# The declaration of all semaphore groups in the GNN stack kernel, rewritten from a generic namespace helper into explicit classes

A Trainium2 kernel in raw Bass, reviewed for correctness before it was run.

## The reference

~~~python
import numpy as np
import jax
import jax.numpy as jnp
def _softmax(x, axis=-1):
    return jax.nn.softmax(x, axis=axis)
def _gelu(x):
    return jax.nn.gelu(x, approximate=True)
def _silu(x):
    return jax.nn.silu(x)
def _sigmoid(x):
    return jax.nn.sigmoid(x)
def _layernorm(x, axis=-1, eps=1e-05):
    m = jnp.mean(x, axis=axis, keepdims=True)
    v = jnp.var(x, axis=axis, keepdims=True)
    return (x - m) / jnp.sqrt(v + eps)
def _scatter_add(tgt, idx, src, axis=0):
    return tgt.at[idx].add(src)
def _segment_sum(src, seg, n):
    return jax.ops.segment_sum(src, seg, n)
kernel_name = 'mk_gnn_preln_d4_gnn_r8_09637a'
def setup_inputs(seed: int=0):
    np.random.seed(seed)
    _w = jnp.asarray
    def _rec_inputs():
        import jax
        import jax.numpy as jnp
        _gk = jax.random.key(seed)
        x = -0.0001126 + 1 * jax.random.normal(jax.random.fold_in(_gk, 1), (1250, 768), jnp.float32)
        src = jax.random.randint(jax.random.fold_in(_gk, 2), (20000,), 0, 1250, jnp.int32)
        dst = jnp.minimum((1250 * jax.random.uniform(jax.random.fold_in(_gk, 3), (20000,)) ** 2.0).astype(jnp.int32), 9999)
        _o = jnp.argsort(dst, stable=True)
        src = src[_o]
        dst = dst[_o]
        edge_type_34 = jax.random.randint(jax.random.fold_in(_gk, 12), (20000,), 0, 34, jnp.int32)
        return (x, src, dst, edge_type_34)
    x, src, dst, edge_type_34 = _rec_inputs()
    def _L0_gnn_setup():
        import jax, jax.numpy as jnp
        import numpy as np
        N_NODES = 1250
        D = 768
        N_EDGES = 20000
        def gcn_conv(x, W, b, src, dst, n_nodes):
            h = x @ W
            deg = jax.ops.segment_sum(jnp.ones_like(dst, dtype=h.dtype), dst, num_segments=n_nodes)
            dinv = jnp.where(deg > 0, jax.lax.rsqrt(deg), 0.0)
            norm = dinv[src] * dinv[dst]
            msgs = h[src] * norm[:, None]
            out = jax.ops.segment_sum(msgs, dst, num_segments=n_nodes)
            return out + b
        def add_self_loops(edge_index, n_nodes):
            loop = jnp.arange(n_nodes, dtype=edge_index.dtype)
            src = jnp.concatenate([edge_index[0], loop])
            dst = jnp.concatenate([edge_index[1], loop])
            return (src, dst)
        key = jax.random.key(seed)
        k1, k2, k3, k4 = jax.random.split(key, 4)
        x = jax.random.normal(k1, (N_NODES, D), dtype=jnp.float32)
        edge_index = jax.random.randint(k2, (2, N_EDGES), 0, N_NODES, dtype=jnp.int32)
        glorot = float(np.sqrt(6.0 / (D + D)))
        W1 = jax.random.uniform(k3, (D, D), jnp.float32, -glorot, glorot)
        W2 = jax.random.uniform(k4, (D, D), jnp.float32, -glorot, glorot)
        b1 = jnp.zeros((D,), jnp.float32)
        b2 = jnp.zeros((D,), jnp.float32)
        return {'x': x, 'W1': W1, 'b1': b1, 'W2': W2, 'b2': b2, 'edge_index': edge_index}
    _L0_gnn_all = _L0_gnn_setup()
    _L0_gnn_in = {k: v for k, v in _L0_gnn_all.items() if k in ('W1', 'b1', 'W2', 'b2')}
    del _L0_gnn_all
    def _L1_gnn_setup():
        import jax, jax.numpy as jnp
        import numpy as np
        N_NODES = 1250
        N_EDGES = 12500
        N_REL = 34
        DIM = 768
        def _graph_encoder(x, edge_index, edge_type, W_rel, W_root, b_rgcn, W_gcn, b_gcn):
            n = x.shape[0]
            src, dst = (edge_index[0], edge_index[1])
            ones = jnp.ones((src.shape[0],), dtype=x.dtype)
            seg = edge_type * n + dst
            agg = jax.ops.segment_sum(x[src], seg, num_segments=N_REL * n)
            cnt = jax.ops.segment_sum(ones, seg, num_segments=N_REL * n)
            mean = agg.reshape(N_REL, n, -1) / jnp.maximum(cnt, 1.0).reshape(N_REL, n, 1)
            h1 = jnp.einsum('rni,rio->no', mean, W_rel) + x @ W_root + b_rgcn
            xw = h1 @ W_gcn
            deg = jax.ops.segment_sum(ones, dst, num_segments=n) + 1.0
            dinv = jax.lax.rsqrt(deg)
            norm = dinv[src] * dinv[dst]
            out = jax.ops.segment_sum(xw[src] * norm[:, None], dst, num_segments=n)
            out = out + xw * (dinv * dinv)[:, None]
            return out + b_gcn
        key = jax.random.key(seed)
        ks = jax.random.split(key, 6)
        scale = 1.0 / np.sqrt(DIM)
        x = jax.random.normal(ks[0], (N_NODES, DIM), dtype=jnp.float32)
        edge_index = jax.random.randint(ks[1], (2, N_EDGES), 0, N_NODES, dtype=jnp.int32)
        edge_type = jax.random.randint(ks[2], (N_EDGES,), 0, N_REL, dtype=jnp.int32)
        W_rel = jax.random.normal(ks[3], (N_REL, DIM, DIM), dtype=jnp.float32) * scale
        W_root = jax.random.normal(ks[4], (DIM, DIM), dtype=jnp.float32) * scale
        b_rgcn = jnp.zeros((DIM,), dtype=jnp.float32)
        W_gcn = jax.random.normal(ks[5], (DIM, DIM), dtype=jnp.float32) * scale
        b_gcn = jnp.zeros((DIM,), dtype=jnp.float32)
        return {'x': x, 'edge_index': edge_index, 'edge_type': edge_type, 'W_rel': W_rel, 'W_root': W_root, 'b_rgcn': b_rgcn, 'W_gcn': W_gcn, 'b_gcn': b_gcn}
    _L1_gnn_all = _L1_gnn_setup()
    _L1_gnn_in = {k: v for k, v in _L1_gnn_all.items() if k in ('W_rel', 'W_root', 'b_rgcn', 'W_gcn', 'b_gcn')}
    del _L1_gnn_all
    def _L2_gnn_setup():
        import jax, jax.numpy as jnp
        import numpy as np
        N_NODES = 1250
        N_EDGES = 12500
        DIM = 768
        NEG_SLOPE = 0.2
        def gat_conv(x, src, dst, W, att_src, att_dst, bias, num_nodes):
            h = x @ W
            a_s = h @ att_src
            a_d = h @ att_dst
            e = jax.nn.leaky_relu(a_s[src] + a_d[dst], NEG_SLOPE)
            m = jax.ops.segment_max(e, dst, num_segments=num_nodes)
            e = jnp.exp(e - m[dst])
            denom = jax.ops.segment_sum(e, dst, num_segments=num_nodes)
            alpha = e / denom[dst]
            msg = alpha[:, None] * h[src]
            out = jax.ops.segment_sum(msg, dst, num_segments=num_nodes)
            return out + bias
        key = jax.random.key(seed)
        ks = jax.random.split(key, 12)
        s = 1.0 / np.sqrt(DIM)
        inp = {'x': jax.random.normal(ks[0], (N_NODES, DIM), dtype=jnp.float32), 'edge_index': jax.random.randint(ks[1], (2, N_EDGES), 0, N_NODES, dtype=jnp.int64), 'W1': jax.random.normal(ks[2], (DIM, DIM), dtype=jnp.float32) * s, 'att_src1': jax.random.normal(ks[3], (DIM,), dtype=jnp.float32) * s, 'att_dst1': jax.random.normal(ks[4], (DIM,), dtype=jnp.float32) * s, 'b1': jnp.zeros((DIM,), dtype=jnp.float32), 'W2': jax.random.normal(ks[5], (DIM, DIM), dtype=jnp.float32) * s, 'att_src2': jax.random.normal(ks[6], (DIM,), dtype=jnp.float32) * s, 'att_dst2': jax.random.normal(ks[7], (DIM,), dtype=jnp.float32) * s, 'b2': jnp.zeros((DIM,), dtype=jnp.float32)}
        return inp
    _L2_gnn_all = _L2_gnn_setup()
    _L2_gnn_in = {k: v for k, v in _L2_gnn_all.items() if k in ('W1', 'att_src1', 'att_dst1', 'b1', 'W2', 'att_src2', 'att_dst2', 'b2')}
    del _L2_gnn_all
    def _L3_gnn_setup():
        import jax, jax.numpy as jnp
        import numpy as np
        N_NODES = 1250
        key = jax.random.key(seed)
        k1, k2, k3 = jax.random.split(key, 3)
        x = jax.random.normal(k1, (N_NODES, 768), dtype=jnp.float32)
        edge_index = jax.random.randint(k2, (2, 12500), 0, N_NODES, dtype=jnp.int32)
        W = jax.random.normal(k3, (768, 768), dtype=jnp.float32) * (1.0 / np.sqrt(768))
        b = jnp.zeros((768,), dtype=jnp.float32)
        return {'x': x, 'edge_index': edge_index, 'W': W, 'b': b}
    _L3_gnn_all = _L3_gnn_setup()
    _L3_gnn_in = {k: v for k, v in _L3_gnn_all.items() if k in ('W', 'b')}
    del _L3_gnn_all
    return {'x': x, 'src': src, 'dst': dst, 'edge_type_34': edge_type_34, 'L0_gnn_W1': _L0_gnn_in['W1'], 'L0_gnn_b1': _L0_gnn_in['b1'], 'L0_gnn_W2': _L0_gnn_in['W2'], 'L0_gnn_b2': _L0_gnn_in['b2'], 'L1_gnn_W_rel': _L1_gnn_in['W_rel'], 'L1_gnn_W_root': _L1_gnn_in['W_root'], 'L1_gnn_b_rgcn': _L1_gnn_in['b_rgcn'], 'L1_gnn_W_gcn': _L1_gnn_in['W_gcn'], 'L1_gnn_b_gcn': _L1_gnn_in['b_gcn'], 'L2_gnn_W1': _L2_gnn_in['W1'], 'L2_gnn_att_src1': _L2_gnn_in['att_src1'], 'L2_gnn_att_dst1': _L2_gnn_in['att_dst1'], 'L2_gnn_b1': _L2_gnn_in['b1'], 'L2_gnn_W2': _L2_gnn_in['W2'], 'L2_gnn_att_src2': _L2_gnn_in['att_src2'], 'L2_gnn_att_dst2': _L2_gnn_in['att_dst2'], 'L2_gnn_b2': _L2_gnn_in['b2'], 'L3_gnn_W': _L3_gnn_in['W'], 'L3_gnn_b': _L3_gnn_in['b']}
def reference(x, src, dst, edge_type_34, L0_gnn_W1, L0_gnn_b1, L0_gnn_W2, L0_gnn_b2, L1_gnn_W_rel, L1_gnn_W_root, L1_gnn_b_rgcn, L1_gnn_W_gcn, L1_gnn_b_gcn, L2_gnn_W1, L2_gnn_att_src1, L2_gnn_att_dst1, L2_gnn_b1, L2_gnn_W2, L2_gnn_att_src2, L2_gnn_att_dst2, L2_gnn_b2, L3_gnn_W, L3_gnn_b):
    import jax
    import jax.numpy as jnp
    def _L0_gnn_ref(x, W1, b1, W2, b2, edge_index):
        import jax, jax.numpy as jnp
        import numpy as np
        N_NODES = 1250
        D = 768
        N_EDGES = 20000
        def gcn_conv(x, W, b, src, dst, n_nodes):
            h = x @ W
            deg = jax.ops.segment_sum(jnp.ones_like(dst, dtype=h.dtype), dst, num_segments=n_nodes)
            dinv = jnp.where(deg > 0, jax.lax.rsqrt(deg), 0.0)
            norm = dinv[src] * dinv[dst]
            msgs = h[src] * norm[:, None]
            out = jax.ops.segment_sum(msgs, dst, num_segments=n_nodes)
            return out + b
        def add_self_loops(edge_index, n_nodes):
            loop = jnp.arange(n_nodes, dtype=edge_index.dtype)
            src = jnp.concatenate([edge_index[0], loop])
            dst = jnp.concatenate([edge_index[1], loop])
            return (src, dst)
        n = x.shape[0]
        src, dst = add_self_loops(edge_index, n)
        h = gcn_conv(x, W1, b1, src, dst, n)
        h = jax.nn.relu(h)
        out = gcn_conv(h, W2, b2, src, dst, n)
        return out
    def _L1_gnn_ref(x, edge_index, edge_type, W_rel, W_root, b_rgcn, W_gcn, b_gcn):
        import jax, jax.numpy as jnp
        import numpy as np
        N_NODES = 1250
        N_EDGES = 12500
        N_REL = 34
        DIM = 768
        def _graph_encoder(x, edge_index, edge_type, W_rel, W_root, b_rgcn, W_gcn, b_gcn):
            n = x.shape[0]
            src, dst = (edge_index[0], edge_index[1])
            ones = jnp.ones((src.shape[0],), dtype=x.dtype)
            seg = edge_type * n + dst
            agg = jax.ops.segment_sum(x[src], seg, num_segments=N_REL * n)
            cnt = jax.ops.segment_sum(ones, seg, num_segments=N_REL * n)
            mean = agg.reshape(N_REL, n, -1) / jnp.maximum(cnt, 1.0).reshape(N_REL, n, 1)
            h1 = jnp.einsum('rni,rio->no', mean, W_rel) + x @ W_root + b_rgcn
            xw = h1 @ W_gcn
            deg = jax.ops.segment_sum(ones, dst, num_segments=n) + 1.0
            dinv = jax.lax.rsqrt(deg)
            norm = dinv[src] * dinv[dst]
            out = jax.ops.segment_sum(xw[src] * norm[:, None], dst, num_segments=n)
            out = out + xw * (dinv * dinv)[:, None]
            return out + b_gcn
        return _graph_encoder(x, edge_index, edge_type, W_rel, W_root, b_rgcn, W_gcn, b_gcn)
    def _L2_gnn_ref(x, edge_index, W1, att_src1, att_dst1, b1, W2, att_src2, att_dst2, b2):
        import jax, jax.numpy as jnp
        import numpy as np
        N_NODES = 1250
        N_EDGES = 12500
        DIM = 768
        NEG_SLOPE = 0.2
        def gat_conv(x, src, dst, W, att_src, att_dst, bias, num_nodes):
            h = x @ W
            a_s = h @ att_src
            a_d = h @ att_dst
            e = jax.nn.leaky_relu(a_s[src] + a_d[dst], NEG_SLOPE)
            m = jax.ops.segment_max(e, dst, num_segments=num_nodes)
            e = jnp.exp(e - m[dst])
            denom = jax.ops.segment_sum(e, dst, num_segments=num_nodes)
            alpha = e / denom[dst]
            msg = alpha[:, None] * h[src]
            out = jax.ops.segment_sum(msg, dst, num_segments=num_nodes)
            return out + bias
        n = x.shape[0]
        loops = jnp.arange(n, dtype=edge_index.dtype)
        src = jnp.concatenate([edge_index[0], loops])
        dst = jnp.concatenate([edge_index[1], loops])
        h = gat_conv(x, src, dst, W1, att_src1, att_dst1, b1, n)
        h = jax.nn.relu(h)
        out = gat_conv(h, src, dst, W2, att_src2, att_dst2, b2, n)
        return out
    def _L3_gnn_ref(x, edge_index, W, b):
        import jax, jax.numpy as jnp
        import numpy as np
        N_NODES = 1250
        n = x.shape[0]
        loops = jnp.arange(n, dtype=edge_index.dtype)
        row = jnp.concatenate([edge_index[0], loops])
        col = jnp.concatenate([edge_index[1], loops])
        ones = jnp.ones(row.shape[0], dtype=x.dtype)
        deg = jax.ops.segment_sum(ones, col, num_segments=n)
        dinv = jnp.where(deg > 0, jax.lax.rsqrt(deg), 0.0)
        norm = dinv[row] * dinv[col]
        h = x @ W
        msg = h[row] * norm[:, None]
        out = jax.ops.segment_sum(msg, col, num_segments=n) + b
        return out
    edge_index = jnp.stack([src, dst])
    h = jnp.maximum(_layernorm(x, axis=-1), 0.0)
    x = x + _L0_gnn_ref(h, L0_gnn_W1, L0_gnn_b1, L0_gnn_W2, L0_gnn_b2, edge_index)
    h = jnp.maximum(_layernorm(x, axis=-1), 0.0)
    x = x + _L1_gnn_ref(h, edge_index, edge_type_34, L1_gnn_W_rel, L1_gnn_W_root, L1_gnn_b_rgcn, L1_gnn_W_gcn, L1_gnn_b_gcn)
    h = jnp.maximum(_layernorm(x, axis=-1), 0.0)
    x = x + _L2_gnn_ref(h, edge_index, L2_gnn_W1, L2_gnn_att_src1, L2_gnn_att_dst1, L2_gnn_b1, L2_gnn_W2, L2_gnn_att_src2, L2_gnn_att_dst2, L2_gnn_b2)
    h = jnp.maximum(_layernorm(x, axis=-1), 0.0)
    x = x + _L3_gnn_ref(h, edge_index, L3_gnn_W, L3_gnn_b)
    return x
_drawn_inputs = setup_inputs
def setup_inputs(seed=0):
    import zlib
    import numpy as np
    out = dict(_drawn_inputs(seed))
    spreads = {'L0_gnn_b1': (0.0, 0.1),
     'L0_gnn_b2': (0.0, 0.1),
     'L1_gnn_b_rgcn': (0.0, 0.1),
     'L1_gnn_b_gcn': (0.0, 0.1),
     'L2_gnn_b1': (0.0, 0.1),
     'L2_gnn_b2': (0.0, 0.1),
     'L3_gnn_b': (0.0, 0.1)}
    factors = {'L2_gnn_att_src1': 7.931,
     'L2_gnn_att_dst1': 41.899,
     'L2_gnn_att_src2': 8.0,
     'L2_gnn_att_dst2': 64.0}
    for name, (base, spread) in spreads.items():
        noise = np.random.default_rng([zlib.crc32(name.encode()), seed]).standard_normal(out[name].shape)
        drawn = base * np.exp(spread * noise) if base else spread * noise
        out[name] = jnp.asarray(drawn.astype(out[name].dtype))
    for name, factor in factors.items():
        out[name] = (out[name] * factor).astype(out[name].dtype)
    return out
~~~

## The kernel before

This version passed the check below.

Parts that the change does not touch are left out, as marked.

~~~python
from contextlib import ExitStack
from types import SimpleNamespace
import concourse.bass as bass
from concourse import mybir
P = 128
F32 = mybir.dt.float32
F32R = mybir.dt.float32r
I32 = mybir.dt.int32
U16 = mybir.dt.uint16
BF16 = mybir.dt.bfloat16
ALU = mybir.AluOpType
ACT = mybir.ActivationFunctionType
AX = mybir.AxisListType
ds = bass.ds
FAR = 1.0e30
EPS = 1.0e-5
SLOPE = 0.2
QUAD = 4
def stage(sem, name, names):
    return SimpleNamespace(**{n: sem(f"{name}_{n}") for n in names.split()})
def gnn_stack(nc, A, out):
    x, src, dst, rel = A["x"], A["src"], A["dst"], A["edge_type_34"]
    N, D = x.shape
    E = src.shape[0]
    NR = A["L1_gnn_W_rel"].shape[0]
    KB = D // P
    KG = KB // 2
    HF = D // 2
    NT = -(-N // P)
    NP = NT * P
    EC = -(-E // P)
    ECP = -(-(EC + QUAD - 1) // QUAD) * QUAD
    EFULL = E // P
    ELAST = E - EFULL * P
    CH = NR + (E - 1) // P
    CH += CH % 2
    RC = CH + 1
    YROWS = ECP * P + P
    LASTROWS = N - (NT - 1) * P
    assert D % (2 * P) == 0 and NT % 2 == 0 and NR % 2 == 0 and KB == 6 and ELAST > 0
    x_state = nc.dram_tensor("x_state", (NP, D), F32).ap()
    h_table = nc.dram_tensor("h_table", (NP, D), F32).ap()
    records = nc.dram_tensor("records", (P * RC, 2), I32).ap()
    messages = nc.dram_tensor("messages", (YROWS, D), F32).ap()
    inv_table = nc.dram_tensor("inv_table", (NP * NR, 1), F32).ap()
    with ExitStack() as ctx:
        def sb(name, shape, dt):
            return ctx.enter_context(nc.sbuf_tensor(name, shape, dt))
        def sem(name):
            return ctx.enter_context(nc.semaphore(name))
        adj = sb("adj", [P, NT, NP], U16)
        h_act = sb("h_act", [P, NT, D], F32)
        xw = sb("xw", [P, 2, NT, D], F32R)
        w_a = sb("w_a", [P, 2, KB, D], F32R)
        w_raw = sb("w_raw", [P, KB, D], F32)
        agg_w = sb("agg_w", [P, 2, NT, P], F32R)
        h_t = sb("h_t", [P, 2, KB, P], F32R)
        rows = sb("rows", [P, 3, D], F32)
        bias = sb("bias", [P, D], F32)
        iota_n = sb("iota_n", [P, NP], U16)
        ident = sb("ident", [P, P], F32)
        ones = sb("ones", [P, P], F32)
        ident_bf = sb("ident_bf", [P, P], BF16)
        ones_r = sb("ones_r", [P, 2], F32R)
        consts = sb("consts", [P, 3], F32)
# ... lines 66 to 99 left out
        run_count = h_flat[:, 0:n_eq]
        eq_rel = raw_flat[:, 0:n_eq // 2].bitcast(BF16)
        eq_tile = h_flat[:, 0:NT * ECP].rearrange("p (t j) -> p t j", t=NT)
        eq_work = h_flat[:, NT * ECP:2 * NT * ECP].rearrange("p (t j) -> p t j", t=NT)
        ohw = P + NP + NR
        oh = h_flat[:, n_eq:n_eq + ohw].bitcast(BF16).rearrange("p (u n) -> p u n", u=2)
        adj_t = rows_flat[:, 0:NP]
        logit = [rows_flat[:, g * (NP // 2):(g + 1) * (NP // 2)].rearrange("p (s d) -> p s d", d=P) for g in range(2)]
        low_best = rows_flat[:, 0:NP]
        pen = rows_flat[:, NP:NP + NP // 2].bitcast(BF16).rearrange("p (u n) -> p u n", u=2)
        xtile = rows[:, 2, :]
        att_rows = [xtile, bias[:]]
        y_raw = [w_raw[:, 2 * b:2 * b + 2, :] for b in range(2)]
        agg_f = agg_w[:].bitcast(F32)
        self_hot = rows_flat[:, NP:NP + (NP + NR) // 2].bitcast(BF16)
        diag = rows_flat[:, NP:NP + 2 * P]
        agg_flat = agg_w[:].rearrange("p a s d -> p (a s d)")
        zero_rows = agg_flat.bitcast(F32)[:, 0:3 * D].rearrange("p (r d) -> p r d", d=D)
        stage_a = rows_flat[:, 0:3 * P].bitcast(I32).rearrange("p (a n) -> p a n", a=3)
        stage_b = rows_flat[0:32, 3 * P:6 * P].bitcast(I32).rearrange("p (a n) -> p a n", a=3)
        float_a = rows_flat[:, 6 * P:9 * P].rearrange("p (a n) -> p a n", a=3)
        float_b = rows_flat[0:32, 9 * P:12 * P].rearrange("p (a n) -> p a n", a=3)
        col_up = rows_flat[:, 12 * P:12 * P + ECP]
        col_down = rows_flat[:, 12 * P + ECP:12 * P + 2 * ECP]
        work0 = 54 * P
        work_i = h_flat[:, work0:work0 + ECP].bitcast(I32)
        work_f = h_flat[:, work0 + ECP:work0 + 2 * ECP]
        col_no = h_flat[:, work0 + 2 * ECP:work0 + 3 * ECP]
        before = h_flat[:, work0 + 3 * ECP:work0 + 3 * ECP + P]
        ps = ctx.enter_context(nc.psum_tensor("ps", [P, 8, 512], F32))
        ps_flat = ps[:].rearrange("p b n -> p (b n)")
        turn_bank = (0, 1, 6)
        def turn_out(k):
            return ps[:, turn_bank[k // 2], (k % 2) * P:(k % 2 + 1) * P]
        def turn_group(g):
            return ps[:, turn_bank[g], 0:2 * P]
        def acc_out(u):
            return ps[:, 2 + 2 * u:4 + 2 * u, 0:HF]
        def halves(ap):
            return ap.rearrange("p (h n) -> p h n", h=2)
        LIST = ["L0a", "L0b"] + ["rel"] * NR + ["root", "L1", "L2a", "L2b", "L3"]
        w_no = {n: LIST.index(n) for n in ("L0a", "L0b", "rel", "root", "L1", "L2a", "L2b", "L3")}
        w_land = [sem(f"w_land{h}") for h in range(2)]
        w_high = sem("w_high")
        w_low = sem("w_low")
        pre = stage(sem, "pre", "pads const zeros rows rows2 floats turned extremes extremes_turned best row tot prefix "
                                "tile_ctl rel_ctl eq_done filled recs rec_ready rec_copy chain")
        x_copy, x_zero, y_zero = sem("x_copy"), sem("x_zero"), sem("y_zero")
        rec_slot = [sem(f"rec_slot{k}") for k in range(4)]
        rec_back = sem("rec_back")
        inv_store = sem("inv_store")
        pool_turn, dve_turn, pe_turn = sem("pool_turn"), sem("dve_turn"), sem("pe_turn")
        C = stage(sem, "adj", "self_hot hot mm evac turned copied inv root dinv chain")
        LN = stage(sem, "ln0", "land stat root norm act chain")
        STAGES = ("L0a", "L0b", "L1", "L2a", "L2b", "L3")
        T_sems = vars(stage(sem, "t", "copied turned high low mm ohigh ofree"))
        T = {n: SimpleNamespace(**T_sems, first=i * NT, last=(i + 1) * NT) for i, n in enumerate(STAGES)}
        SUM, NORM = "bias xin xadd xout ", "stat root norm act chain "
        G = {"L0a": stage(sem, "gL0a", "bias norm act"),
             "L0b": stage(sem, "gL0b", SUM + NORM + "table"),
             "L1": stage(sem, "gL1", SUM + NORM),
             "L2a": stage(sem, "gL2a", "bias norm act chain"),
             "L2b": stage(sem, "gL2b", SUM + NORM),
             "L3": stage(sem, "gL3", SUM)}
        G_sems = vars(stage(sem, "g", "high low mm ofree"))
        for n in STAGES:
            vars(G[n]).update(G_sems, first=T[n].first, last=T[n].last)
        S = {n: stage(sem, "s" + n, "att_row pen best turned diag row z clip exp mask chain kept") for n in ("L2a", "L2b")}
        R = stage(sem, "rel", "addr got wgot wkept turned high low mm ybuf yout stored")
        y_store = [sem(f"y_store{u}") for u in range(2)]
        Q = stage(sem, "sum", "bias copied turned high low mm yhigh ylow ymm ofree")
        y_land = [sem(f"y_land{b}") for b in range(2)]
        block = ctx.enter_context(nc.Block())
        RESID = ("L0b", "L1", "L2b", "L3")
        BIAS = {"L0a": "L0_gnn_b1", "L0b": "L0_gnn_b2", "L1": "L1_gnn_b_gcn", "L2a": "L2_gnn_b1", "L2b": "L2_gnn_b2",
                "L3": "L3_gnn_b"}
        DENSE = {"L0a": "L0_gnn_W1", "L0b": "L0_gnn_W2", "root": "L1_gnn_W_root", "L1": "L1_gnn_W_gcn",
                 "L2a": "L2_gnn_W1", "L2b": "L2_gnn_W2", "L3": "L3_gnn_W"}
        QMAX = NT * (ECP // QUAD)
        BH = NT // 2
        def tile_pairs(eng, body):
            with eng.Fori(0, NT // 2 - 1) as i:
                for u in range(2):
                    body(2 * i + u, u, True, True)
            body(NT - 2, 0, True, False)
            body(NT - 1, 1, False, False)
        def bounds(eng, table, at, hi):
            return (eng.value_load(table[0:1, ds(at, 1)], min_val=0, max_val=hi),
                    eng.value_load(table[0:1, ds(at + 1, 1)], min_val=0, max_val=hi))
        def quads(eng, t):
            q0, q1 = bounds(eng, ctl_quad, t, QMAX)
            return q0, q1, eng.value_load(ctl_col[0:1, ds(t, 1)], min_val=0, max_val=EC - 1)
        def column(c0, q, q0, k, last=ECP - 1):
            return nc.s_assert_within(c0 + q * QUAD + k - q0 * QUAD, 0, last,
                                      skip_runtime_bounds_check_because="a tile's quads end within the padded columns")
        def tile_rows(ap, t):
            return ap[:, ds(t, 1), :].rearrange("p a d -> p (a d)")
        def score_row(t, which):
            return ps_flat[:, ds(t % 2 * (6 * 512) + which * 512, P)]
        @block.sync
        def _(sp):
            for a, v in enumerate((src, dst, rel)):
                sp.dma_start(stage_a[:, a, :], v[0:P * P].rearrange("(j i) -> j i", i=P)).then_inc(pre.rows, 16)
            sp.wait_ge(pre.pads, 1)
            for a, v in enumerate((src, dst, rel)):
                sp.dma_start(stage_b[0:EFULL - P, a, :], v[P * P:EFULL * P].rearrange("(j i) -> j i", i=P))\
                  .then_inc(pre.rows2, 16)
                sp.dma_start(stage_b[EFULL - P:EFULL - P + 1, a, 0:ELAST], v[EFULL * P:E].rearrange("(j i) -> j i", j=1))\
                  .then_inc(pre.rows2, 16)
            sp.dma_start(x_state[0:N, :], x).then_inc(x_copy, 16)
            sp.wait_ge(pre.zeros, 1)
            sp.dma_start(x_state[N:NP, :], zero_rows[0:NP - N, 0, :]).then_inc(x_zero, 16)
            at = E
            while at < ECP * P:
                n = min(ECP * P - at, 3 * 80)
                sp.dma_start(messages[at:at + n, :].rearrange("(p r) d -> p r d", r=3), zero_rows[0:n // 3, :, :])\
                  .then_inc(y_zero, 16)
                at += n
            sp.wait_ge(pre.filled, 1)
            sp.dma_start(records.rearrange("(p c) w -> p c w", p=P), rec_in[:]).then_inc(pre.recs, 16)
            def half_weights(h, w):
                sp.dma_start(w_raw[:, 3 * h:3 * h + 3, :], w[3 * h * P:3 * (h + 1) * P, :].rearrange("(k p) d -> p k d", p=P))\
# ... lines 222 to 226 left out
            def bias_row(name, signal, after, count):
                sp.wait_ge(after, count)
                sp.dma_start(bias[:], A[name].rearrange("(a d) -> a d", a=1).broadcast_to([P, D])).then_inc(signal, 16)
            def residual_tiles(n):
                g = G[n]
                def one(t, u, more, _):
                    sp.wait_ge(g.xout, 16 * t)
                    if n != "L3":
                        sp.wait_ge(g.norm, t)
                    sp.dma_start(xtile, x_state[ds(t * P, P), :]).then_inc(g.xin, 16)
                    sp.wait_ge(g.xadd, t + 1)
                    if n != "L3":
                        sp.dma_start(x_state[ds(t * P, P), :], xtile).then_inc(g.xout, 16)
                    elif more:
                        sp.dma_start(out[ds(t * P, P), :], xtile).then_inc(g.xout, 16)
                    else:
                        sp.dma_start(out[t * P:N, :], xtile[0:LASTROWS, :]).then_inc(g.xout, 16)
                    if n == "L0b":
                        sp.wait_ge(g.table, 16 * t)
                        sp.wait_ge(g.act, t + 1)
                        sp.dma_start(h_table[ds(t * P, P), :], tile_rows(h_act, t)).then_inc(g.table, 16)
                tile_pairs(sp, one)
                sp.wait_ge(g.xout, 16 * NT)
                if n == "L0b":
                    sp.wait_ge(g.table, 16 * NT)
            sp.wait_ge(pre.eq_done, 1)
            for h in range(2):
                half_weights(h, A[DENSE["L0a"]])
            sp.wait_ge(C.inv, NT)
            sp.dma_start(inv_table.rearrange("(t p r) a -> p t (r a)", p=P, r=NR), inv_cnt).then_inc(inv_store, 16)
            sp.wait_ge(x_copy, 16)
            sp.wait_ge(x_zero, 16)
            sp.wait_ge(y_zero, 16 * 2)
            sp.wait_ge(C.turned, NT)
            def first_norm(t, u, more, _):
                sp.wait_ge(LN.norm, t)
                sp.dma_start(xtile, x_state[ds(t * P, P), :]).then_inc(LN.land, 16)
            tile_pairs(sp, first_norm)
            sp.wait_ge(inv_store, 16)
# ... lines 266 to 271 left out
            with sp.Fori(1, NR) as r:
                for h in range(2):
                    sp.wait_ge(w_low, r * 2 + (w_no["rel"] * 2 - 1 + h))
                    sp.dma_start(w_raw[:, 3 * h:3 * h + 3, :],
                                 w_rel[ds(r, 1), 3 * h * P:3 * (h + 1) * P, :].rearrange("a (k p) d -> p (a k) d", p=P))\
                      .then_inc(w_land[h], 16)
            dense_weights(w_no["root"], A[DENSE["root"]])
            bias_row("L1_gnn_b_rgcn", Q.bias, G["L0b"].ofree, G["L0b"].last + 2)
            sp.wait_ge(w_low, 2 * (w_no["root"] + 1))
            sp.wait_ge(R.stored, 1)
            with sp.Fori(0, NT) as t:
                q0, q1, c0 = quads(sp, t)
                with sp.Fori(q0, q1) as q:
                    for b in range(2):
                        j = column(c0, q, q0, 2 * b, ECP - 2)
                        sp.wait_ge(Q.ylow, q * QUAD + 2 * b + 2)
                        sp.dma_start(y_raw[b], messages[ds(j * P, 2 * P), :].rearrange("(a p) d -> p a d", p=P))\
                          .then_inc(y_land[b], 16)
            sp.wait_ge(Q.ofree, NT + 2)
            for h in range(2):
                half_weights(h, A[DENSE["L1"]])
# ... lines 293 to 295 left out
            for n, last, nxt in (("L2a", "L1", "L2b"), ("L2b", "L2a", "L3")):
                sp.wait_ge(G[last].ofree, G[last].last + 2)
                if n == "L2a":
                    sp.wait_ge(G[last].norm, NT)
                for k, part in enumerate(("src", "dst")):
                    a = A[f"L2_gnn_att_{part}{1 if n == 'L2a' else 2}"]
                    sp.dma_start(att_rows[k], a.rearrange("(a d) -> a d", a=1).broadcast_to([P, D])).then_inc(S[n].att_row, 16)
                bias_row(BIAS[n], G[n].bias, T[n].ofree, T[n].last + 2)
                dense_weights(w_no[nxt], A[DENSE[nxt]])
                if n == "L2b":
                    sp.wait_ge(S[n].best, 2 * NT)
                    residual_tiles(n)
            bias_row(BIAS["L3"], G["L3"].bias, G["L2b"].ofree, G["L2b"].last + 2)
            sp.wait_ge(G["L2b"].norm, NT)
            residual_tiles("L3")
        @block.gpsimd
        def _(pool):
            pool.memset(stage_b, -1).then_inc(pre.pads, 1)
            pool.memset(agg_f, 0.0).then_inc(pre.zeros, 1)
            pool.memset(ident[:], 0.0).then_inc(pre.const, 1)
            pool.memset(before[:], 1.0).then_inc(pre.const, 1)
            pool.memset(ones[:], 1.0).then_inc(pre.const, 1)
            pool.memset(ones_r[:].bitcast(F32), 1.0).then_inc(pre.const, 1)
            pool.memset(consts[:, 0:1], EPS).then_inc(pre.const, 1)
            pool.memset(consts[:, 1:2], FAR).then_inc(pre.const, 1)
            pool.iota(consts[:, 2:3], pattern=[[1, 1]], base=CH, channel_multiplier=RC,
                      allow_small_or_imprecise_dtypes=True).then_inc(pre.const, 1)
            pool.iota(iota_n[:], pattern=[[1, NP]], base=0, channel_multiplier=0,
                      allow_small_or_imprecise_dtypes=True).then_inc(pre.const, 1)
            pool.iota(node_of[:], pattern=[[P, NT]], base=0, channel_multiplier=1,
                      allow_small_or_imprecise_dtypes=True).then_inc(pre.const, 1)
            pool.iota(col_no, pattern=[[1, ECP]], base=0, channel_multiplier=0,
                      allow_small_or_imprecise_dtypes=True).then_inc(pre.const, 1)
            pool.iota(col_up, pattern=[[1, ECP]], base=1, channel_multiplier=0,
                      allow_small_or_imprecise_dtypes=True).then_inc(pre.const, 1)
            pool.iota(col_down, pattern=[[-1, ECP]], base=ECP, channel_multiplier=0,
                      allow_small_or_imprecise_dtypes=True).then_inc(pre.const, 1)
            pool.memset(w_index[:], 0).then_inc(pre.const, 1)
            pool.wait_ge(pre.const, 13)
            pool.affine_select(out=ident[:], in_=ident[:], compare_op=ALU.not_equal, fill=1.0, base=0,
                               pattern=[[-1, P]], channel_multiplier=1).then_inc(pre.const, 1)
            pool.affine_select(out=before[:], in_=before[:], compare_op=ALU.is_gt, fill=0.0, base=0,
                               pattern=[[1, P]], channel_multiplier=-1).then_inc(pre.const, 1)
            pool.memset(rec_in[:, :, 0:1], 0).then_inc(pre.const, 1)
            pool.iota(rec_in[:, :, 1:2], pattern=[[0, RC], [1, 1]], base=ECP * P, channel_multiplier=1).then_inc(pre.const, 1)
            pool.iota(rec_out[:, :, 2:3], pattern=[[P, ECP], [1, 1]], base=0, channel_multiplier=1).then_inc(pre.const, 1)
            pool.wait_ge(pre.const, 18)
            pool.sem_inc(pre.filled, 1)
            pool.wait_ge(pre.recs, 16)
            pool.wait_ge(pre.rec_ready, 1)
            def put(j, k, turn):
                pool.wait_ge(rec_slot[k], 16 * turn)
                pool.sem_inc(pool_turn, 1)
                pool.tensor_copy(rec_stage[:, k, :], rec_out[:, ds(j, 1), :].rearrange("p a w -> p (a w)"))\
                    .then_inc(pre.rec_copy, 1)
                pool.wait_ge(pre.rec_copy, j + 1)
                pool.sem_inc(pool_turn, 1)
                pool.indirect_dma_start(out=records, out_offset=bass.IndirectOffsetOnAxis(rec_stage[:, k, 0:1], 0),
# ... lines 354 to 363 left out
            pool.wait_ge(rec_back, 16)
            pool.wait_ge(G["L0b"].table, 16 * NT)
            def gather(c, copied):
                pool.tensor_copy(gather_at[:], rec_in[:, ds(c, 1), 0:1].rearrange("p a w -> p (a w)")).then_inc(R.addr, 1)
                pool.tensor_copy(w_at[:], w_index[:, ds(c, 1)]).then_inc(R.addr, 1)
                pool.wait_ge(R.addr, copied)
                pool.sem_inc(pool_turn, 1)
                pool.indirect_dma_start(out=rows[:, 0, :], out_offset=None, in_=h_table,
                                        in_offset=bass.IndirectOffsetOnAxis(gather_at[:], 0)).then_inc(R.got, 16)
                pool.indirect_dma_start(out=w_got[:], out_offset=None, in_=inv_table,
                                        in_offset=bass.IndirectOffsetOnAxis(w_at[:], 0)).then_inc(R.wgot, 16)
            gather(0, 2)
            pairs = pool.value_load(ctl_half[0:1, 0:1], min_val=1, max_val=CH // 2)
            with pool.Fori(0, pairs) as i:
                for u in range(2):
                    c = 2 * i + u
                    pool.wait_ge(R.wgot, c * 16 + 16)
                    pool.sem_inc(pool_turn, 1)
                    pool.tensor_copy(w_edge[:, ds(c, 1)], w_got[:]).then_inc(R.wkept, 1)
                    pool.wait_ge(R.wkept, c + 1)
                    pool.sem_inc(pool_turn, 1)
                    pool.wait_ge(R.turned, KG * c + KG)
                    pool.sem_inc(pool_turn, 1)
                    gather(c + 1, 3 * c + 4)
                    pool.wait_ge(y_store[u], 16 * i)
                    pool.sem_inc(R.ybuf, 1)
                    pool.tensor_copy(scatter_at[:, u:u + 1], rec_in[:, ds(c, 1), 1:2].rearrange("p a w -> p (a w)"))\
                        .then_inc(R.addr, 1)
                    pool.wait_ge(R.addr, 3 * c + 5)
                    pool.sem_inc(pool_turn, 1)
                    pool.wait_ge(R.yout, c + 3)
                    pool.sem_inc(pool_turn, 1)
                    pool.indirect_dma_start(out=messages, out_offset=bass.IndirectOffsetOnAxis(scatter_at[:, u:u + 1], 0),
                                            in_=rows[:, 1 + u, :], in_offset=None).then_inc(y_store[u], 16)
            for s, n in ((y_store[0], 0), (y_store[1], 0), (R.got, 16), (R.wgot, 16)):
                pool.wait_ge(s, pairs * (32 if n else 16) + n)
# ... lines 400 to 402 left out
        def _(act):
# ... lines 404 to 409 left out
            def turn_high(s, t, busy):
                for g in range(KG):
                    act.wait_ge(s.turned, KG * t + (g + 1))
                    if busy:
                        act.wait_ge(s.mm, KG * t + (g + 1 - KG))
                    act.activation(h_t[:, 0, 2 * g:2 * g + 2, :], turn_group(g).rearrange("p (k n) -> p k n", k=2), ACT.Copy)\
                       .then_inc(s.high, 1)
            def transform(n):
                s = T[n]
                turn_high(s, s.first, False)
                def one(t, u, more, _):
                    if more:
                        turn_high(s, t + (s.first + 1), True)
                    act.wait_ge(s.mm, KG * t + KG * (s.first + 1))
                    act.activation(halves(tile_rows(xw[:, 0], t)), acc_out(u), ACT.Copy,
                                   scale=dinv[:, ds(t, 1)] if n not in S else 1.0).then_inc(s.ohigh, 1)
                tile_pairs(act, one)
            def root_and_relu(s, t, root):
                if root:
                    act.wait_ge(s.stat, t + 1)
                    act.activation(mv[:, 2:3], mv[:, 1:2], ACT.Sqrt, bias=consts[:, 0:1]).then_inc(s.root, 1)
                act.wait_ge(s.norm, t + 1)
                act.activation(tile_rows(h_act, t), tile_rows(h_act, t), ACT.Relu).then_inc(s.act, 1)
            def agg_gcn(n):
                g = G[n]
                def high(t, busy):
                    for k in range(2):
                        if busy:
                            act.wait_ge(g.mm, 2 * t + (2 * g.first + k - 1))
                        act.activation(agg_w[:, 0, BH * k:BH * (k + 1), :], adj[:, BH * k:BH * (k + 1), ds(t * P, P)], ACT.Copy)\
                           .then_inc(g.high, 1)
                high(0, False)
                def one(t, u, more, _):
# ... lines 443 to 447 left out
            def agg_gat(n):
                g, s = G[n], S[n]
                act.wait_ge(T[n].ofree, T[n].last + 2)
                for k in range(2 * NT):
                    if k >= 2:
                        act.wait_ge(s.best, k - 1)
                    act.activation(pen[:, k % 2, :], adj[:, k // 2, (k % 2) * (NP // 2):(k % 2 + 1) * (NP // 2)], ACT.Relu,
                                   bias=consts[:, 1:2], scale=-FAR).then_inc(s.pen, 1)
                def weights(t, busy):
                    act.wait_ge(s.row, t + 1)
                    for k in range(2):
                        if busy:
                            act.wait_ge(g.low, 2 * t + (2 * g.first + k - 1))
                        for b in range(BH):
                            ins = act.activation(logit[k][:, b, :], score_row(t, 0), ACT.Identity,
                                                 bias=att_s[:, BH * k + b:BH * k + b + 1])
                        ins.then_inc(s.z, 1)
                    for k in range(2):
                        act.wait_ge(s.clip, 2 * t + (k + 1))
                        act.activation(logit[k], logit[k], ACT.Exp).then_inc(s.exp, 1)
                    for k in range(2):
                        act.wait_ge(s.mask, 2 * t + (k + 1))
                        if busy:
                            act.wait_ge(g.mm, 2 * t + (2 * g.first + k - 1))
                        act.activation(agg_w[:, 0, BH * k:BH * (k + 1), :], logit[k], ACT.Copy).then_inc(g.high, 1)
                act.wait_ge(s.turned, 1)
                weights(0, False)
                def one(t, u, more, _):
# ... lines 476 to 478 left out
                tile_pairs(act, one)
            act.wait_ge(pre.tile_ctl, 2)
            act.wait_ge(pre.const, 18)
            with act.Fori(0, NT) as t:
                q1 = act.value_load(ctl_quad[0:1, ds(t + 1, 1)], min_val=0, max_val=QMAX)
                act.wait_ge(C.mm, q1 * QUAD + 2)
                act.wait_ge(C.turned, t)
                act.activation(adj_t, ps_flat[:, 0:NP], ACT.Copy, accum_out=deg[:, ds(t, 1)]).then_inc(C.evac, 1)
                act.wait_ge(C.turned, t + 1)
                act.activation(adj[:, :, ds(t * P, P)], ps_flat[:, 3 * 512:3 * 512 + NP].rearrange("p (s d) -> p s d", d=P),
                               ACT.Copy).then_inc(C.copied, 1)
            act.wait_ge(C.evac, NT)
            act.activation(small[:, 7, 0:NT], deg[:], ACT.Sqrt).then_inc(C.root, 1)
            split_high(w_no["L0a"], 0, C.evac, NT)
            tile_pairs(act, lambda t, u, more, _: root_and_relu(LN, t, True))
# ... lines 494 to 499 left out
            act.sem_inc(R.yout, 2)
            act.wait_ge(G["L0b"].mm, 2 * G["L0b"].last)
            turn_high(R, 0, False)
            with act.Fori(0, NR // 2) as i:
                for u in range(2):
# ... lines 505 to 507 left out
                    with act.Fori(c0, c1) as c:
                        turn_high(R, c + 1, True)
                        act.wait_ge(R.mm, c * KG + KG)
                        act.wait_ge(R.ybuf, c + 1)
                        act.activation(rows[:, ds(c % 2 + 1, 1), :].rearrange("p a (h n) -> p (a h) n", h=2),
                                       ps[:, ds(c % 2 * 2 + 2, 2), 0:HF], ACT.Copy).then_inc(R.yout, 1)
            with act.Fori(0, NT) as t:
                for g in range(KG):
                    act.wait_ge(Q.turned, KG * t + (g + 1))
                    act.wait_ge(Q.mm, KG * t)
                    act.activation(h_t[:, 0, 2 * g:2 * g + 2, :], turn_group(g).rearrange("p (k n) -> p k n", k=2), ACT.Copy)\
                       .then_inc(Q.high, 1)
                q0, q1, c0 = quads(act, t)
                with act.Fori(q0, q1) as q:
                    for k in range(QUAD):
                        act.wait_ge(y_land[k // 2], q * 16 + 16)
                        act.wait_ge(Q.ymm, q * QUAD + (k + 1))
                        j = column(c0, q, q0, k)
                        act.activation(y_part[:, 0, k, :], y_raw[k // 2][:, k % 2, :], ACT.Copy,
                                       scale=w_edge[:, ds(j, 1)]).then_inc(Q.yhigh, 1)
            split_high(w_no["L1"], 0, Q.mm, KG * NT)
            transform("L1")
# ... lines 530 to 540 left out
        def _(dve):
            done = [0]
            def link(ins):
                done[0] += 1
                ins.then_inc(pre.chain, 1)
                dve.wait_ge(pre.chain, done[0])
            def split_low(n, slot):
                for h in range(2):
# ... lines 549 to 552 left out
            def turn_low(s, t):
                for g in range(KG):
                    dve.wait_ge(s.high, KG * t + (g + 1))
                    dve.tensor_tensor(h_t[:, 1, 2 * g:2 * g + 2, :], turn_group(g).rearrange("p (k n) -> p k n", k=2),
                                      h_t[:, 0, 2 * g:2 * g + 2, :].bitcast(F32), ALU.subtract).then_inc(s.low, 1)
            def transform(n):
                s = T[n]
                def copy(t, u):
                    dve.tensor_copy(rows[:, u, :], tile_rows(h_act, t)).then_inc(s.copied, 1)
                copy(0, 0)
                turn_low(s, s.first)
                if n in S:
                    dve.wait_ge(S[n].att_row, 32)
                def one(t, u, more, _):
                    if more:
                        dve.wait_ge(s.turned, KG * t + KG * s.first)
                        copy(t + 1, 1 - u)
                        turn_low(s, t + (s.first + 1))
                    dve.wait_ge(s.ohigh, t + (s.first + 1))
                    ins = dve.scalar_tensor_tensor(
                        halves(tile_rows(xw[:, 1], t)), acc_out(u), 1.0 if n in S else dinv[:, ds(t, 1)],
                        halves(tile_rows(xw[:, 0], t).bitcast(F32)), ALU.mult, ALU.subtract)
                    if n in S:
                        dve.wait_ge(S[n].kept, t)
                        dve.sem_inc(dve_turn, 1)
                        for k in range(2):
                            ins = dve.tensor_tensor_reduce(halves(agg_flat[:, k * D:(k + 1) * D]), acc_out(u), halves(att_rows[k]),
                                                           1.0, 0.0, ALU.mult, ALU.add, att_two[:, k, :])
                    ins.then_inc(s.ofree, 1)
                    if n in S:
                        dve.wait_ge(s.ofree, t + (s.first + 3))
                        dve.tensor_copy(att[:, :, ds(t, 1)], att_two[:]).then_inc(S[n].kept, 1)
                if n == STAGES[0]:
                    dve.sem_inc(s.ofree, 2)
                tile_pairs(dve, one)
            def normalize(s, t, chain, wait_chain):
                dve.bn_stats(stats[:, 0, :], xtile[:, 0:HF])
                dve.bn_stats(stats[:, 1, :], xtile[:, HF:D]).then_inc(s.chain, 1)
                dve.wait_ge(s.chain, wait_chain + 1)
                dve.sem_inc(dve_turn, 1)
                dve.bn_aggr(mv[:, 0:2], stats[:].rearrange("p a b -> p (a b)")).then_inc(s.stat, 1)
                dve.wait_ge(s.root, t + 1)
                dve.reciprocal(mv[:, 3:4], mv[:, 2:3]).then_inc(s.chain, 1)
                dve.wait_ge(s.chain, wait_chain + 2)
                dve.wait_ge(s.stat, t + 1)
                dve.tensor_scalar(tile_rows(h_act, t), xtile, mv[:, 0:1], mv[:, 3:4], ALU.subtract, ALU.mult)\
                   .then_inc(s.norm, 1)
            def finish(n, t, u):
                g = G[n]
                dve.wait_ge(g.mm, 2 * t + 2 * (g.first + 1))
                scale = dinv[:, ds(t, 1)]
                if n in S:
                    dve.reciprocal(mv[:, 4:5], ps[:, 2 + 2 * u, HF:HF + 1]).then_inc(g.chain, 1)
                    dve.wait_ge(g.chain, (3 * t if n in RESID else t) + 1)
                    scale = mv[:, 4:5]
                ins = dve.scalar_tensor_tensor(halves(tile_rows(h_act, t)), acc_out(u), scale, halves(bias[:]),
                                               ALU.mult, ALU.add)
                ins.then_inc(g.ofree, 1)
                if n not in RESID:
                    dve.wait_ge(g.ofree, t + (g.first + 3))
                    dve.sem_inc(g.norm, 1)
                    return
                dve.wait_ge(g.ofree, t + (g.first + 3))
                dve.wait_ge(g.xin, t * 16 + 16)
                dve.tensor_tensor(xtile, xtile, tile_rows(h_act, t), ALU.add).then_inc(g.xadd, 1)
                if n != "L3":
                    dve.wait_ge(g.xadd, t + 1)
                    normalize(g, t, None, 3 * t + 1 if n in S else 2 * t)
            def agg_gcn(n):
                g = G[n]
                def low(t):
                    for k in range(2):
                        dve.wait_ge(g.high, 2 * t + (2 * g.first + k + 1))
                        b = slice(BH * k, BH * (k + 1))
                        dve.tensor_tensor(agg_w[:, 1, b, :], adj[:, b, ds(t * P, P)], agg_f[:, 0, b, :], ALU.subtract)\
# ... lines 628 to 1010 left out
def kernel(**inputs):
# ... lines 1012 to 1016 left out
    for name, value in inputs.items():
        a = np.ascontiguousarray(value)
        arrays[f"in_{name}"] = a
        args[name] = nc.dram_tensor(f"in_{name}", a.shape, mybir.dt.from_np(a.dtype), kind="ExternalInput").ap()
    shape = inputs["x"].shape
    out = nc.dram_tensor("out_0", shape, F32, kind="ExternalOutput").ap()
# ... lines 1023 to 1026 left out
~~~

## The change

The change replaces the string-driven `stage` helper and its `SimpleNamespace` objects with one small class per semaphore group, so that every semaphore appears as a named attribute. `Transform` and `Aggregation` hold the counters shared by the six dense stages together with each stage's `first` and `last` tile counts. `Aggregation` allocates its optional semaphores from three flags (residual, normed and attention), and `table` from its name. The engine programs, buffers and waits stay as they were.

~~~diff
--- before.py
+++ after.py
@@ -1,6 +1,5 @@
 from contextlib import ExitStack
-from types import SimpleNamespace
 import concourse.bass as bass
 from concourse import mybir
 P = 128
 F32 = mybir.dt.float32
@@ -15,10 +14,109 @@
 FAR = 1.0e30
 EPS = 1.0e-5
 SLOPE = 0.2
 QUAD = 4
-def stage(sem, name, names):
-    return SimpleNamespace(**{n: sem(f"{name}_{n}") for n in names.split()})
+class EdgeSems:
+    def __init__(self, sem):
+        self.pads = sem("pre_pads")
+        self.const = sem("pre_const")
+        self.zeros = sem("pre_zeros")
+        self.rows = sem("pre_rows")
+        self.rows2 = sem("pre_rows2")
+        self.floats = sem("pre_floats")
+        self.turned = sem("pre_turned")
+        self.extremes = sem("pre_extremes")
+        self.extremes_turned = sem("pre_extremes_turned")
+        self.best = sem("pre_best")
+        self.row = sem("pre_row")
+        self.tot = sem("pre_tot")
+        self.prefix = sem("pre_prefix")
+        self.tile_ctl = sem("pre_tile_ctl")
+        self.rel_ctl = sem("pre_rel_ctl")
+        self.eq_done = sem("pre_eq_done")
+        self.filled = sem("pre_filled")
+        self.recs = sem("pre_recs")
+        self.rec_ready = sem("pre_rec_ready")
+        self.rec_copy = sem("pre_rec_copy")
+        self.chain = sem("pre_chain")
+class AdjSems:
+    def __init__(self, sem):
+        self.self_hot = sem("adj_self_hot")
+        self.hot = sem("adj_hot")
+        self.mm = sem("adj_mm")
+        self.evac = sem("adj_evac")
+        self.turned = sem("adj_turned")
+        self.copied = sem("adj_copied")
+        self.inv = sem("adj_inv")
+        self.root = sem("adj_root")
+        self.dinv = sem("adj_dinv")
+        self.chain = sem("adj_chain")
+class NormSems:
+    def __init__(self, sem):
+        self.land = sem("ln0_land")
+        self.stat = sem("ln0_stat")
+        self.root = sem("ln0_root")
+        self.norm = sem("ln0_norm")
+        self.act = sem("ln0_act")
+        self.chain = sem("ln0_chain")
+class RelSems:
+    def __init__(self, sem):
+        self.addr = sem("rel_addr")
+        self.got = sem("rel_got")
+        self.wgot = sem("rel_wgot")
+        self.wkept = sem("rel_wkept")
+        self.turned = sem("rel_turned")
+        self.high = sem("rel_high")
+        self.low = sem("rel_low")
+        self.mm = sem("rel_mm")
+        self.ybuf = sem("rel_ybuf")
+        self.yout = sem("rel_yout")
+        self.stored = sem("rel_stored")
+class SumSems:
+    def __init__(self, sem):
+        self.bias = sem("sum_bias")
+        self.copied = sem("sum_copied")
+        self.turned = sem("sum_turned")
+        self.high = sem("sum_high")
+        self.low = sem("sum_low")
+        self.mm = sem("sum_mm")
+        self.yhigh = sem("sum_yhigh")
+        self.ylow = sem("sum_ylow")
+        self.ymm = sem("sum_ymm")
+        self.ofree = sem("sum_ofree")
+class ScoreSems:
+    def __init__(self, sem, name):
+        self.att_row = sem(f"{name}_att_row")
+        self.pen = sem(f"{name}_pen")
+        self.best = sem(f"{name}_best")
+        self.turned = sem(f"{name}_turned")
+        self.diag = sem(f"{name}_diag")
+        self.row = sem(f"{name}_row")
+        self.z = sem(f"{name}_z")
+        self.clip = sem(f"{name}_clip")
+        self.exp = sem(f"{name}_exp")
+        self.mask = sem(f"{name}_mask")
+        self.chain = sem(f"{name}_chain")
+        self.kept = sem(f"{name}_kept")
+class Transform:
+    def __init__(self, sems, first, tiles):
+        self.copied, self.turned, self.high, self.low, self.mm, self.ohigh, self.ofree = sems
+        self.first, self.last = first, first + tiles
+class Aggregation:
+    def __init__(self, sem, name, sems, first, tiles, residual, normed, attention):
+        self.high, self.low, self.mm, self.ofree = sems
+        self.first, self.last = first, first + tiles
+        self.bias = sem(f"{name}_bias")
+        if residual:
+            self.xin, self.xadd, self.xout = sem(f"{name}_xin"), sem(f"{name}_xadd"), sem(f"{name}_xout")
+        if normed:
+            self.norm, self.act = sem(f"{name}_norm"), sem(f"{name}_act")
+        if residual and normed:
+            self.stat, self.root = sem(f"{name}_stat"), sem(f"{name}_root")
+        if (residual and normed) or attention:
+            self.chain = sem(f"{name}_chain")
+        if name == "gL0b":
+            self.table = sem(f"{name}_table")
 def gnn_stack(nc, A, out):
     x, src, dst, rel = A["x"], A["src"], A["dst"], A["edge_type_34"]
     N, D = x.shape
     E = src.shape[0]
@@ -141,37 +239,29 @@
         w_no = {n: LIST.index(n) for n in ("L0a", "L0b", "rel", "root", "L1", "L2a", "L2b", "L3")}
         w_land = [sem(f"w_land{h}") for h in range(2)]
         w_high = sem("w_high")
         w_low = sem("w_low")
-        pre = stage(sem, "pre", "pads const zeros rows rows2 floats turned extremes extremes_turned best row tot prefix "
-                                "tile_ctl rel_ctl eq_done filled recs rec_ready rec_copy chain")
+        pre = EdgeSems(sem)
         x_copy, x_zero, y_zero = sem("x_copy"), sem("x_zero"), sem("y_zero")
         rec_slot = [sem(f"rec_slot{k}") for k in range(4)]
         rec_back = sem("rec_back")
         inv_store = sem("inv_store")
         pool_turn, dve_turn, pe_turn = sem("pool_turn"), sem("dve_turn"), sem("pe_turn")
-        C = stage(sem, "adj", "self_hot hot mm evac turned copied inv root dinv chain")
-        LN = stage(sem, "ln0", "land stat root norm act chain")
+        C = AdjSems(sem)
+        LN = NormSems(sem)
         STAGES = ("L0a", "L0b", "L1", "L2a", "L2b", "L3")
-        T_sems = vars(stage(sem, "t", "copied turned high low mm ohigh ofree"))
-        T = {n: SimpleNamespace(**T_sems, first=i * NT, last=(i + 1) * NT) for i, n in enumerate(STAGES)}
-        SUM, NORM = "bias xin xadd xout ", "stat root norm act chain "
-        G = {"L0a": stage(sem, "gL0a", "bias norm act"),
-             "L0b": stage(sem, "gL0b", SUM + NORM + "table"),
-             "L1": stage(sem, "gL1", SUM + NORM),
-             "L2a": stage(sem, "gL2a", "bias norm act chain"),
-             "L2b": stage(sem, "gL2b", SUM + NORM),
-             "L3": stage(sem, "gL3", SUM)}
-        G_sems = vars(stage(sem, "g", "high low mm ofree"))
-        for n in STAGES:
-            vars(G[n]).update(G_sems, first=T[n].first, last=T[n].last)
-        S = {n: stage(sem, "s" + n, "att_row pen best turned diag row z clip exp mask chain kept") for n in ("L2a", "L2b")}
-        R = stage(sem, "rel", "addr got wgot wkept turned high low mm ybuf yout stored")
+        t_sems = [sem(f"t_{n}") for n in ("copied", "turned", "high", "low", "mm", "ohigh", "ofree")]
+        g_sems = [sem(f"g_{n}") for n in ("high", "low", "mm", "ofree")]
+        RESID = ("L0b", "L1", "L2b", "L3")
+        T = {n: Transform(t_sems, i * NT, NT) for i, n in enumerate(STAGES)}
+        G = {n: Aggregation(sem, "g" + n, g_sems, i * NT, NT, n in RESID, n != "L3", n in ("L2a", "L2b"))
+             for i, n in enumerate(STAGES)}
+        S = {n: ScoreSems(sem, "s" + n) for n in ("L2a", "L2b")}
+        R = RelSems(sem)
         y_store = [sem(f"y_store{u}") for u in range(2)]
-        Q = stage(sem, "sum", "bias copied turned high low mm yhigh ylow ymm ofree")
+        Q = SumSems(sem)
         y_land = [sem(f"y_land{b}") for b in range(2)]
         block = ctx.enter_context(nc.Block())
-        RESID = ("L0b", "L1", "L2b", "L3")
         BIAS = {"L0a": "L0_gnn_b1", "L0b": "L0_gnn_b2", "L1": "L1_gnn_b_gcn", "L2a": "L2_gnn_b1", "L2b": "L2_gnn_b2",
                 "L3": "L3_gnn_b"}
         DENSE = {"L0a": "L0_gnn_W1", "L0b": "L0_gnn_W2", "root": "L1_gnn_W_root", "L1": "L1_gnn_W_gcn",
                  "L2a": "L2_gnn_W1", "L2b": "L2_gnn_W2", "L3": "L3_gnn_W"}
~~~

## The check

The check is the build for the chip, then a run in the instruction-level simulator with its race detector on. The run must end, and the outputs must be finite and agree with the reference within bounds. The ways it can end:

A. it passes
B. a data race: two accesses to the same memory (SBUF, PSUM or DRAM) that nothing orders, a PSUM bank conflict among them
C. a semaphore race: a wait that different increments can meet, or an increment or clear that is not ordered with a wait and can change what the wait sees
D. deadlock or hang: instructions wait on each other for ever, whether the build finds the cycle, the simulator stops, or the run times out
E. NaN or inf turns up in an output or on the way
F. wrong values: finite, but they differ from the reference by more than the check allows
G. a read of memory that was never written or still holds another tile's data, or an access out of bounds
H. the build refuses the kernel: no space, an operand or instruction that the hardware rules do not allow, or a check of the builder such as low-precision accumulation
I. the chip stops the program with an error

## The review, before the run

The diff touches only declarations. No instruction, wait, increment, buffer, PSUM bank or shape is edited. What can break is therefore a missing or extra attribute, a swapped pair of semaphores, a shared counter that became private (or the reverse), a wrong `first`/`last`, a name used before it is bound, or the semaphore budget.

**Shared counters (highest risk).** The T and G waits are cumulative over stages, for example `act.wait_ge(s.mm, KG * t + KG * (s.first + 1))` and `dve.wait_ge(g.ofree, t + (g.first + 3))`. They work only if all six stages hold the same semaphore objects. `t_sems` and `g_sems` are each built once, outside the dict comprehensions, and passed to every `Transform` and `Aggregation`. Sharing is preserved, and no stage starts from a fresh zero.

**Positional unpacking.** `Transform` unpacks `copied, turned, high, low, mm, ohigh, ofree`, and `t_sems` is built from those names in that order. `Aggregation` unpacks `high, low, mm, ofree`, and `g_sems` has that order. No pair is swapped, and both lengths match (7 and 4).

**Offsets.** NT is ceil(1250/128) = 10. Old: `first=i * NT, last=(i + 1) * NT`. New: `first, first + tiles` with `i * NT` and `NT`. For L1 (i = 2) both give 20 and 30. The wait on `G["L0b"].last + 2` is still 22.

**Conditional attributes of G:**
- L0a (no residual, normed): bias, norm, act. Old: the same three.
- L0b: bias, xin, xadd, xout, norm, act, stat, root, chain, table. Old: SUM + NORM + table, the same ten. The `name == "gL0b"` test matches because the caller passes `"g" + n`.
- L1: the same without table, nine.
- L2a (normed, attention): bias, norm, act, chain. `finish` needs this chain for the reciprocal and gets it through `or attention`.
- L2b: nine, with one chain allocated once, as before.
- L3 (residual, not normed): bias, xin, xadd, xout. The chain condition is false, as in the old SUM list.

Total 39 in both versions.

**Fixed groups, compared name by name.**
- `EdgeSems` 21 against 21.
- `AdjSems` 10 against 10.
- `NormSems` 6 against 6.
- `RelSems` 11 against 11.
- `SumSems` 10 against 10.
- `ScoreSems` 12, instantiated for L2a and L2b separately, as before.

Each attribute gets a separate `sem(...)` call with a distinct name. No two attributes alias one semaphore, so no wait can be met by a foreign increment.

**Budget.** Groups: 21+10+6+7+39+4+24+11+10 = 132. The visible loose ones (w_land, w_high, w_low, x_copy, x_zero, y_zero, rec_slot, rec_back, inv_store, three turns, y_store, y_land) add 20. That is about 152, unchanged and below the 256 per NeuronCore that the Trainium skill's overview states, of which some are reserved. Allocation order changes (`g_sems` now precedes the per-stage ones), so indices differ, but every visible use goes through an object rather than a number.

**Binding order.** `RESID` moved above G, which now reads it, and stays visible to the engine closures. `STAGES` and `NT` are bound earlier. The new class names do not collide with the local functions `transform` and `agg_gcn`.

**Removed names.** `stage`, `SimpleNamespace`, `T_sems`, `G_sems`, `SUM` and `NORM` are gone. Every visible use was in the replaced lines. `stage_a` and `stage_b` are unrelated tensor views.

**Memory, banks, numerics.** The instruction streams and wait values are identical, so ordering, PSUM use and arithmetic carry over from the version that passed.

The place that deserves least trust is `Aggregation`'s flag logic, because it replaces explicit lists with conditions. All six rows check out. The residual doubt is a use of a removed helper in lines not shown, which would stop the build with a name error.

Chances: A 96%, B 0.5%, C 0.5%, D 0.7%, E 0.2%, F 0.4%, G 0.2%, H 1.3%, I 0.2%.

Forecast: A

## The result

The version passed the check.

## Why

The diff edits declarations only; no engine program, wait, increment, buffer or bank changes. The version before had passed. The question is therefore whether each attribute that the engine code uses still exists, still stands for its own semaphore, and is still shared or private as before.

**Sharing across stages.** This is the riskiest place, because the waits are cumulative. `t_sems` and `g_sems` are each one list, built once outside the comprehensions, and the same list goes to every `Transform` and `Aggregation`. All six stages count on the same objects.

A small slip would be to build `g_sems` inside the loop. With NT = 10, L0b has `first` = 10. In `finish`, its tile 0 begins with `dve.wait_ge(g.mm, 2 * t + 2 * (g.first + 1))`, a wait for 22. The waits shown count `g.mm` at two per tile, so ten tiles would bring a fresh counter to 20 at most. A fresh counter could never meet that wait (not run).

**Offsets.** The old form was `first=i * NT, last=(i + 1) * NT`. The new form is `self.first, self.last = first, first + tiles` with `i * NT` and `NT`. Both give 10 and 20 for L0b, and 30 and 40 for L2a. Passing `i` in place of `i * NT` would let later stages meet waits on counts left by earlier ones (not run).

**Optional semaphores.** The three flags and the name must reproduce six explicit lists.

| Stage | Semaphores of its own |
|---|---|
| L0a | 3 |
| L0b | 10 |
| L1 | 9 |
| L2a | 4 |
| L2b | 9 |
| L3 | 4 |

These are the old contents row by row, 39 in all. The delicate row is L2a: `finish` uses `g.chain` for every stage in `S`, and L2a is not residual. The clause `or attention` supplies it. Without that clause the build would stop on a missing attribute (not run). L2b meets both sides of the condition but gets one `chain`.

`table` depends on the string `gL0b`, which the call's `"g" + n` produces. In the lines shown it is used only where `n == "L0b"` and as `G["L0b"].table`.

**Fixed groups.** `EdgeSems` has 21 names, `AdjSems` 10, `NormSems` 6, `RelSems` 11 and `SumSems` 10. `ScoreSems` has 12 and is made once for L2a and once for L2b. Each matches its old string. Every attribute has its own `sem` call with its own name, so none doubles for another. A copied line that kept an old attribute name would leave another attribute missing, and the build would stop where the engine code uses it. Two attributes sharing one object could let a wait be met by the wrong increment (not run).

**Order of binding.** `RESID` is now read while G is built, and it was moved above that line. Left below, it would be read before assignment and stop the build (not run).

**Budget.** The groups come to 132 and the other declarations shown to 20, about 152 before and after, against the 256 on the core, of which some are reserved.

The evidence does not settle whether this protocol has slack. It shows that the rewrite carries over a scheme that had passed. The TensorE program is among the lines left out. That those lines use no removed helper follows from the pass, not from a line quoted here.

## On a chip

No chip run is shown, so a simulator pass leaves behaviour on silicon open for this version as for the one before. The order of the `sem` calls changed, so the semaphores may get other hardware numbers; the code shown reaches them only through objects. The Trainium skill's DMA page asks that a DMA semaphore be 0 at its first DMA use, and no line shown resets one.

## The review in hindsight

The forecast was right. The deciding steps were the check that the shared counters are "each built once, outside the dict comprehensions" and the comparison of G's six rows against the old lists. Those are the two places where this rewrite was most likely to change behaviour; the first was closed by reading where the lists are built, the second by comparing names and counts.

One point was imprecise. The review lists "a swapped pair of semaphores" as a way to break and clears it with "No pair is swapped". A consistent swap in `Transform` would have done no harm: one unpacking line serves all six stages, and the engine code reaches the semaphores through those attributes. Exchanging `high` and `low` there would only exchange two physical semaphores under the same protocol. What matters is that attributes exist, are distinct, and are shared by the right stages. The check was true but closed a risk that was not there.

The remaining doubt, a removed helper used in lines not printed, was stated plainly with its likely symptom, a name error at build. The pass removes it.

## What to carry to other kernels

When semaphore declarations are rewritten without touching the engine programs, check four things: every used attribute exists, no two attributes that had separate semaphores now share one, counters with cumulative waits are still one object across all stages, and the offsets keep their values. Replace each new condition by the list it yields per stage and compare it with the old list. Check that anything the new constructors read is bound before them, and that the semaphore total stays within what is left of the 256 per core that the Trainium skill gives, of which some are reserved.
